# A two-layer conditioned transformer with attention, top-two experts and an MLP

A Trainium2 kernel in raw Bass, and a series of changes to it. Each change is traced through the code, then its result is given.

The kernel runs two transformer layers over B = 2 samples of 512 tokens by 144 channels. Each layer has modulated layer norms and 16-head attention; layer 0 then uses gated experts and layer 1 a plain MLP. The sp queue and the vector, scalar and tensor engines each walk the same stage list SCHED in their own instruction streams, and banks_used assigns each stage its turns on three S_BANKS, which the vector engine empties, and three T_BANKS, which the scalar engine empties. The counters s_full, s_free, t_full and t_free hand banks between the tensor engine and those two engines. The sp queue moves weights, modulation rows, query and key parts and score maxima, and each group of transfers has a semaphore that its readers wait on.

## The kernel

This version passes the check below. Parts that the changes do not touch are left out, as marked.

~~~python
from contextlib import ExitStack
import concourse.bass as bass
from concourse import mybir
F32 = mybir.dt.float32
BF16 = mybir.dt.bfloat16
I32 = mybir.dt.int32
ALU = mybir.AluOpType
ACT = mybir.ActivationFunctionType
AX = mybir.AxisListType
P = 128
B, N, C = 2, 512, 144
NT = N // P
NH, HD = 16, 9
CR = C - P
E, HID = 4, 4 * C
CH = E * HID // P
E2 = E // 2
CHH = CH // 2
CH1 = -(-HID // P)
L = 2
EPS = 1e-6
SCALE = HD ** -0.5
PARTS = 3
PAIRS = PARTS * PARTS * HD
MROW = 96
MPARTS = 2
SROWS = MROW + MPARTS
G = 4
HG = NH // G
UNIT_LEAD = 7
OW = 32
STACK = {0: ((0, 2), (16, 1), (32, 0)), 1: ((49, 1), (65, 0)), 2: ((82, 0),)}
BIAS_ROWS = (48, 81, 98)
ROWS = 99
MASK1, MASK2 = 49, 82
WCOLS = {}
_at = 0
for _name, _n in (("qkv0", 3 * C), ("proj0", C), ("gate", E), ("w1", E * HID),
                  ("qkv1", 3 * C), ("proj1", C), ("fc1", HID)):
    WCOLS[_name] = (_at, _n)
    _at += _n
WN = _at
def schedule():
    s = [("ada", 0, 0), ("lnstat",), ("ln", 0, 0), ("ada", 0, 1), ("ada", 0, 2), ("turn", 0, 0, "a"), ("ln", 0, 1),
         ("qkv", 0, 0), ("turn", 0, 1, "a"), ("qkv", 0, 1), ("ada", 1, 0), ("ada", 1, 1), ("ada", 1, 2)]
    s += [("max", 0, u) for u in range(UNIT_LEAD)]
    for l in range(L):
        n0 = B * l
        after = {(4, 3): [("osplit", l, 0)], (5, 0): [("turn", l, 0, "a")], (5, 1): [("proj", l, 0), ("ln", l, 2)],
                 (6, 3): [("turn", l, 0, "b")]}
        if l == 0:
            after[7, 0] = [("gate", 0)]
        else:
            after[0, 2] = [("turn", l, 1, "a")]
            after[0, 3] = [("qkv", l, 1)]
        for g in range(B * HG):
            for k in range(NT):
                s += [("slot", n0, g, k)] + after.get((g, k), [])
        s += [("tail", n0, 0)]
        if l == 0:
            s += [("fc1", 0, 0, 0, 5), ("tail", n0, 1), ("tail", n0, 2), ("osplit", l, 1), ("fc1", 0, 0, 5, CHH),
                  ("turn", l, 1, "a"), ("fc2", 0, 0, 0), ("proj", l, 1), ("ln", l, 3), ("fc2", 0, 0, 1),
                  ("fc1", 0, 1, 0, CHH), ("turn", l, 1, "b"), ("fc2", 0, 1, 0), ("gate", 1), ("fc2", 0, 1, 1),
                  ("ln", 1, 0), ("fc1", 1, 0, 0, CHH), ("turn", 1, 0, "a"), ("fc2", 1, 0, 0), ("qkv", 1, 0),
                  ("fc2", 1, 0, 1)]
            s += [("fc1", 1, 1, 0, 6), ("max", B, 0), ("fc1", 1, 1, 6, CHH), ("max", B, 1), ("fc2", 1, 1, 0),
                  ("max", B, 2), ("max", B, 3), ("fc2", 1, 1, 1), ("ln", 1, 1), ("max", B, 4), ("max", B, 5),
                  ("max", B, 6)]
        else:
            s += [("mlp1", 0), ("tail", n0, 1), ("tail", n0, 2), ("osplit", l, 1), ("turn", l, 1, "a"),
                  ("proj", l, 1), ("ln", l, 3), ("mlp2", 0), ("turn", l, 1, "b"), ("mlp1", 1), ("mlp2", 1)]
    return s
SCHED = schedule()
LATE0, LATE1 = 10, 6
def unit_of(stage):
    u = stage[2] if stage[0] == "max" else NT * stage[2] + stage[3] + UNIT_LEAD if stage[0] == "slot" else None
    return u if u is not None and u < B * NH else None
def turns_pair(stage):
    if stage[0] not in ("max", "slot"):
        return None
    u = stage[2] if stage[0] == "max" else NT * stage[2] + stage[3] + UNIT_LEAD
    return (NH * stage[1] + u) // 2 - 1 if u % 2 == 0 and 2 <= u <= B * NH else None
def finishes(stage):
    if stage[0] == "slot" and stage[2]:
        return stage[2] - 1, stage[3]
    if stage[0] == "tail":
        return B * HG - 1, stage[2]
    return None, None
def banks_used(stage):
    kind, s, t = stage[0], 0, 0
    if kind == "ada":
        t = B if stage[1:] == (0, 0) else 1
    elif kind == "turn":
        t = 2
    elif kind == "qkv":
        t = 3 + NT // 2
    elif kind == "proj":
        s = NT // 2
    elif kind == "gate":
        s = 1
    elif kind == "fc1":
        t = stage[4] - stage[3]
    elif kind == "fc2":
        s = NT
    elif kind == "mlp1":
        t = CH1
    elif kind == "mlp2":
        s = NT
    if kind == "slot":
        t += G
    u = unit_of(stage)
    if u is not None:
        s += NT
    if turns_pair(stage) is not None:
        t += 1
    if finishes(stage)[1] == 2:
        s += 1
    return s, t
S_AT, T_AT = [0], [0]
# ... lines 120 to 123 left out
WHERE = {}
for _i, _stage in enumerate(SCHED):
    WHERE[_stage] = _i
PAIR_STAGE = [i for i, stage in enumerate(SCHED) if turns_pair(stage) is not None]
def pair_turned(pair):
    return T_AT[PAIR_STAGE[pair] + 1]
def tile_used(i):
    _, l, b, buf = SCHED[i]
    if buf == "b":
        return max(j for j, s in enumerate(SCHED)
                   if j > i and (s[:2] == ("fc1", b) if l == 0 else s == ("mlp1", b)))
    return min(j for j, s in enumerate(SCHED) if j > i and s[0] in ("qkv", "proj"))
BACK_STAGE = [i for i, stage in enumerate(SCHED) if finishes(stage)[1] == 2]
def turned_back(gn):
    return S_AT[BACK_STAGE[gn] + 1]
def scores_ended(n):
    n0, b = n - n % B, n % B
    return T_AT[WHERE[("slot", n0, HG * (b + 1) - 1, NT - 1)]] + G
def hidden_parts(e):
    lo, parts = (e % E2) * HID, []
    while lo < (e % E2 + 1) * HID:
        hi = min((lo // P + 1) * P, (e % E2 + 1) * HID)
        parts.append((lo // P, lo % P, lo % P + hi - lo))
        lo = hi
    return parts
def build(nc, t, out):
    ctx = ExitStack()
    with ctx:
        def sb(name, shape, dt=F32):
            return ctx.enter_context(nc.sbuf_tensor(name, shape, dt))
        def sem(name):
            return ctx.enter_context(nc.semaphore(name))
        banks = [ctx.enter_context(nc.psum_tensor(f"bank{i}", [P, 512], F32)) for i in range(8)]
        S_BANKS, T_BANKS, O_BANKS = banks[0:3], banks[3:6], banks[6:8]
        NS, NTB = len(S_BANKS), len(T_BANKS)
        qk_dram = nc.dram_tensor("qk_parts", (B * L, 2, PARTS, HD * NH, N), BF16, kind="Internal").ap()
        mod_dram = nc.dram_tensor("modulation", (L, 3, B, 2, C), F32, kind="Internal").ap()
        ident = sb("ident", [P, P])
        identb = sb("identb", [P, P], BF16)
        ones = sb("ones", [P, P])
        mask1 = sb("mask1", [P, 1])
        mask2 = sb("mask2", [P, 1])
        before = sb("before", [P, E, E])
# ... lines 167 to 220 left out
        gmax = sb("gmax", [P, NT])
        gex = sb("gex", [P, NT, E])
        gsum = sb("gsum", [P, NT])
        cw = [sb(f"cw{b}", [P, NT, E]) for b in range(B)]
        y = sb("y", [P, NT, C])
        attn = sb("attn", [P, NT, C])
        mod_row = {(l, part): place[0:B, 2 * half:2 * half + 2, :]
                   for l, part, place, half in ((0, 1, y, 0), (0, 2, y, 1), (1, 0, attn, 0), (1, 1, attn, 1),
                                                (1, 2, oN[1], 0))}
        ld_x = [sem(f"ld_x{b}") for b in range(B)]
        ld_c = sem("ld_c")
        ld_ada = [sem(f"ld_ada{l}") for l in range(L)]
        ld_qkv = sem("ld_qkv")
        ld_raw = [sem("ld_raw0"), sem("ld_raw1")]
        ld_w = [sem(f"ld_w{l}") for l in range(L)]
        c_ready = sem("c_ready")
        buf_ready = sem("buf_ready")
        s_full, s_free = sem("s_full"), sem("s_free")
        t_full, t_free = sem("t_full"), sem("t_free")
        silu_exp = sem("silu_exp")
        silu_done = sem("silu_done")
        mod_out = sem("mod_out")
        mod_in = [[sem(f"mod_in{l}{part}") for part in range(3)] for l in range(L)]
        w_split = sem("w_split")
        w_ready = sem("w_ready")
        pool_step = sem("pool_step")
        nat_ready = sem("nat_ready")
        qk_split = sem("qk_split")
        qk_out = [sem(f"qk_out{n}") for n in range(B * L)]
        qk_in = [sem(f"qk_in{n}") for n in range(B * L)]
        m_first = sem("m_first")
        m_split = sem("m_split")
        m_in = [sem(f"m_in{i}") for i in range(4)]
        p_used = sem("p_used")
        o_copied = sem("o_copied")
        x_ready = sem("x_ready")
        logit_ready = sem("logit_ready")
        gate_exp = sem("gate_exp")
        cw_ready = sem("cw_ready")
# ... lines 260 to 263 left out
        def _(sp):
            def row(v):
                return v.rearrange("(a n) -> a n", a=1)
            names = (("L0_cond_w_adaln", "L0_cond_b_adaln"), ("L1_cond_w_ada", "L1_cond_b_ada"))
            for b in range(B):
                sp.dma_start(x[:, b], t["x"][b].rearrange("(t p) c -> p t c", p=P)).then_inc(ld_x[b], 16)
            for l, (w, bias) in enumerate(names):
                sp.dma_start(wada[l], t[w][0:P]).then_inc(ld_ada[l], 16)
                sp.dma_start(wadar[l][0:CR], t[w][P:C]).then_inc(ld_ada[l], 16)
                sp.dma_start(wadar[l][CR:CR + 1], row(t[bias])).then_inc(ld_ada[l], 16)
                if l == 0:
                    sp.dma_start(wqkv[0][:, :], t["L0_cond_w_qkv"][0:P]).then_inc(ld_qkv, 16)
            w2f = t["L0_cond_w2"].rearrange("e h c -> (e h) c").rearrange("(k p) c -> p k c", p=P)
            full = HID // P
            late = [(0, wproj[0][:, :], t["L0_cond_w_proj"][0:P]), (0, wgate[:, :], t["L0_cond_w_gate"][0:P])]
            late += [(0, w1[:, e * HID:(e + 1) * HID], t["L0_cond_w1"][e, 0:P, :]) for e in range(E)]
            for k in range(0, CH, CH // 3):
                late.append((0, w2[:, k * C:(k + CH // 3) * C].rearrange("p (k c) -> p k c", c=C),
                             w2f[:, k:k + CH // 3, :]))
            late += [(0, b2bc[:, :, :], t["L0_cond_b2"].partition_broadcast(P)),
                     (1, wqkv[1][:, :], t["L1_cond_w_qkv"][0:P]),
                     (1, wproj[1][:, :], t["L1_cond_w_proj"][0:P]),
                     (1, wfc1[:, :], t["L1_cond_w_fc1"][0:P]),
                     (1, wfc2[:, 0:full, :], t["L1_cond_w_fc2"][0:full * P].rearrange("(k p) c -> p k c", p=P)),
                     (1, wfc2[0:HID - full * P, full, :], t["L1_cond_w_fc2"][full * P:HID]),
                     (1, bfc2[:, :], t["L1_cond_b_fc2"].partition_broadcast(P))]
            assert len(late) == LATE0 + LATE1
            for i, stage in enumerate(SCHED):
                if stage[0] == "qkv":
                    _, l, b = stage
                    n = B * l + b
                    parts = qk_dram[n]
                    main = (HD - 1) * NH
                    for c, w, r, rows, lo in ((0, 0, 0, main, 0), (1, 1, 0, main, 0),
                                              (2, 0, 0, NH, main), (2, 1, NH, NH, main)):
                        sp.wait_ge(qk_split, 3 * n + c + 1)
                        sp.dma_start(parts[w, :, lo:lo + rows, :].rearrange("i r n -> r i n"),
                                     qkp[n][r:r + rows, c, :, :]).then_inc(qk_out[n], 16)
                    sp.wait_ge(qk_out[n], 4 * 16)
                    if n < B:
                        sp.wait_ge(buf_ready, n + 1)
                    else:
                        sp.wait_ge(t_full, scores_ended(n - B))
                    src = parts[1].rearrange("j (d h) n -> (j d) (h n)", h=NH)
                    sp.dma_start(Ks[b][0:PAIRS, :, :],
                                 src.unsqueeze(0).to_broadcast([PARTS, PARTS * HD, NH * N])).then_inc(qk_in[n], 16)
                    for i_ in range(PARTS):
                        r = HD * PARTS * i_
                        src = parts[0, i_].rearrange("(d h) n -> d (h n)", h=NH)
                        sp.dma_start(Qs[b][r:r + HD * PARTS, :, :],
                                     src.unsqueeze(0).to_broadcast([PARTS, HD, NH * N])).then_inc(qk_in[n], 16)
                if stage[0] == "ada" and stage[1:] != (0, 0):
                    _, l, part = stage
                    sp.wait_ge(t_free, T_AT[i + 1])
                    sp.dma_start(mod_dram[l, part], mod_row[l, part]).then_inc(mod_out, 16)
                    sp.wait_ge(mod_out, 16 * (3 * l + part))
                    sp.dma_start(mod[l][:, :, 2 * part:2 * part + 2, :],
                                 mod_dram[l, part].partition_broadcast(P)).then_inc(mod_in[l][part], 16)
                if stage == ("max", 0, UNIT_LEAD - 1):
                    for l in range(L):
                        for part in range(l == 0, 3):
                            sp.wait_ge(mod_in[l][part], 16)
                if stage[0] == "slot" and late:
                    l, place, source = late.pop(0)
                    sp.dma_start(place, source).then_inc(ld_w[l], 16)
                pair = turns_pair(stage)
                if pair is not None:
                    n, h = 2 * pair // NH, 2 * pair % NH
                    sp.wait_ge(t_free, T_AT[i + 1])
                    if n < B:
                        sp.wait_ge(buf_ready, n + 1)
                    else:
                        sp.wait_ge(t_full, scores_ended(n - B))
                    sp.dma_start(Qs[n % B][MROW:SROWS, h:h + 2, :], mT[:, pair % 2, :]).then_inc(m_in[pair % 4], 16)
        @block.gpsimd
        def _(pool):
            G_ = nc.gpsimd
# ... lines 341 to 344 left out
            def load_raw(name):
# ... lines 346 to 348 left out
                for rows in STACK.values():
                    lo, k = rows[0][0], len(rows)
                    if name == "w1":
                        for e in range(E):
                            src = t[w][e, P:C, :].unsqueeze(0).to_broadcast([k, CR, HID])
                            pool.dma_start(wraw[lo:lo + k * CR, a + e * HID:a + (e + 1) * HID], src).then_inc(done, 16)
                    else:
                        src = t[w][P:C, :].unsqueeze(0).to_broadcast([k, CR, n])
# ... lines 357 to 362 left out
            def link(ins):
                step[0] += 1
                ins.then_inc(pool_step, 1)
                pool.wait_ge(pool_step, step[0])
            def split_weights(a, n):
                raw, stk = wraw[:, a:a + n], wstk[:, a:a + n]
                link(G_.tensor_copy(stk, raw))
                link(G_.tensor_scalar(stk, stk, mask1[0:ROWS, 0:1], 0.0, ALU.mult, ALU.add))
                link(G_.tensor_tensor(raw, raw, stk, ALU.add))
                link(G_.tensor_copy(stk, raw))
                link(G_.tensor_scalar(stk, stk, mask2[0:ROWS, 0:1], 0.0, ALU.mult, ALU.add))
                return G_.tensor_tensor(stk, raw, stk, ALU.add)
# ... lines 375 to 409 left out
        def _(dve):
            V = nc.vector
            step = [0]
            def link(ins):
                step[0] += 1
                ins.then_inc(dve_step, 1)
                dve.wait_ge(dve_step, step[0])
            def take(at):
                dve.wait_ge(s_full, at + 1)
                return S_BANKS[at % NS]
            turn_stages = [i for i, stage in enumerate(SCHED) if stage[0] == "turn"]
            prepared = [0]
            def natural_free():
                if prepared[0]:
                    dve.wait_ge(t_full, T_AT[turn_stages[prepared[0] - 1] + 1])
                prepared[0] += 1
            def split_stack(src):
                col = {part: [r for rows in STACK.values() for r, q in rows if q == part] for part in range(PARTS)}
                at = {part: [stN[:, :, r:r + CR] for r in rows] for part, rows in col.items()}
                yield V.tensor_copy(at[0][0], src)
                V.tensor_copy(at[0][1], at[0][0])
                V.tensor_copy(at[0][2], at[0][0])
                yield V.tensor_tensor(rest[:, :, :], src, at[0][0], ALU.subtract)
                yield V.tensor_copy(at[1][0], rest[:, :, :])
                yield V.tensor_copy(at[1][1], at[1][0])
                V.tensor_tensor(at[2][0], rest[:, :, :], at[1][0], ALU.subtract).then_inc(nat_ready, 1)
            def heads_innermost(l):
                a = WCOLS[f"qkv{l}"][0]
                for src, dst in ((wqkv[l][:, :], wqk[l][:, :]), (wstk[:, a:a + 3 * C], wqk_stk[l][:, :])):
                    for w in range(2):
                        ins = V.tensor_copy(dst[:, w * P:(w + 1) * P].rearrange("p (d h) -> p d h", h=NH),
                                      src[:, w * C:(w + 1) * C].rearrange("p (h d) -> p d h", d=HD)[:, 0:HD - 1, :])
                    ins = V.tensor_copy(dst[:, 2 * P:2 * C], src[:, HD - 1:2 * C:HD])
                ins.then_inc(w_ready, 1)
            def norm_stats(bs):
                for b in range(B)[bs]:
                    for k in range(NT):
                        ins = V.bn_stats(stats[:, b, k, :], x[:, b, k, :])
                yield ins
                for b in range(B)[bs]:
                    for k in range(NT):
                        ins = V.bn_aggr(mv[:, b, k, :], stats[:, b, k, :])
                yield ins
                yield V.tensor_scalar(var[:, bs, :], mv[:, bs, :, 1], EPS, None, ALU.add)
                r, bits = rs[:, bs, :], rs[:, bs, :].bitcast(I32)
                yield V.tensor_single_scalar(bits, var[:, bs, :].bitcast(I32), 1, ALU.arith_shift_right)
                yield V.tensor_scalar(bits, bits, -1.0, float(0x5F3759DF), ALU.mult, ALU.add)
                for _ in range(3):
                    yield V.tensor_tensor(nw[:, bs, 0, :], r, r, ALU.mult)
                    yield V.scalar_tensor_tensor(nw[:, bs, 1, :], nw[:, bs, 0, :], -0.5, var[:, bs, :],
                                                 ALU.mult, ALU.mult)
                    yield V.scalar_tensor_tensor(r, nw[:, bs, 1, :], 1.5, r, ALU.add, ALU.mult)
            def norm_apply(l, b, shift, scale):
                natural_free()
                for k in range(NT):
                    ins = V.scalar_tensor_tensor(hN[:, k, :], x[:, b, k, :], mv[:, b, k, 0:1], mod[l][:, b, scale, :],
                                                 ALU.subtract, ALU.mult)
                yield ins
                for k in range(NT):
                    ins = V.scalar_tensor_tensor(hN[:, k, :], hN[:, k, :], rs[:, b, k:k + 1], mod[l][:, b, shift, :],
                                                 ALU.mult, ALU.add)
                yield ins
                yield from split_stack(hN[:, :, P:C])
            waiting = []
            def advance():
                while waiting:
                    gen, last = waiting[0]
                    if last is not None:
                        dve.wait_ge(dve_step, last)
                    ins = next(gen, None)
                    if ins is not None:
                        step[0] += 1
                        ins.then_inc(dve_step, 1)
                        waiting[0] = (gen, step[0])
                        return
                    waiting.pop(0)
            def finish():
                while waiting:
                    advance()
            def run(gen):
                finish()
                waiting.append((gen, None))
                finish()
            def split_max_first(pair, s_at):
                if pair >= 2:
                    dve.wait_ge(t_full, pair_turned(pair - 2))
                dve.wait_ge(s_free, s_at)
                V.tensor_copy(mpart[:, pair % 2, 0, :], nmax[:, pair % 2, :]).then_inc(m_first, 1)
            def split_max_second(pair):
                dve.wait_ge(m_first, pair + 1)
                V.tensor_tensor(mpart[:, pair % 2, 1, :], nmax[:, pair % 2, :], mpart[:, pair % 2, 0, :],
                                ALU.subtract).then_inc(m_split, 1)
            def gate_rows(l, b, gate, tiles):
                return mod[l][:, b, gate, :].unsqueeze(1).to_broadcast([P, tiles, C])
# ... lines 504 to 507 left out
            for i, stage in enumerate(SCHED):
                kind, s_at = stage[0], S_AT[i]
                if kind == "ada":
                    if stage[1:] == (0, 0):
                        dve.wait_ge(silu_exp, 2)
                        V.tensor_scalar(ex[:, :], ex[:, :], 1.0, None, ALU.add)
                        link(V.tensor_scalar(exr[:, :], exr[:, :], 1.0, None, ALU.add))
# ... lines 515 to 522 left out
                elif kind == "lnstat":
                    for b in range(B):
                        dve.wait_ge(ld_x[b], 16)
                    run(norm_stats(slice(0, B)))
                elif kind == "ln":
                    _, l, which = stage
                    b = which % B
                    if l == 0 and which < B:
                        dve.wait_ge(t_free, T_AT[WHERE[("ada", 0, 0)] + 1])
                    else:
                        for part in range(3):
                            if l or part:
                                dve.wait_ge(mod_in[l][part], 16)
                        waiting.append((norm_stats(slice(b, b + 1)), None))
                    waiting.append((norm_apply(l, b, 3 * (which // B), 3 * (which // B) + 1), None))
                elif kind == "turn":
                    finish()
                    if prepared[0] == 1:
                        dve.wait_ge(ld_qkv, 16)
                        dve.wait_ge(w_split, 1)
                        heads_innermost(0)
                elif kind == "qkv":
# ... lines 545 to 549 left out
                    for part in range(PARTS):
                        for c, rows in ((0, P), (1, P), (2, 2 * NH)):
                            if part == 0:
                                dve.wait_ge(t_free, T_AT[i] + c + 1)
                                ins = V.tensor_tensor(f[0:rows, c, :], f[0:rows, c, :], q[0:rows, c, 0, :], ALU.subtract)
                            else:
                                dve.wait_ge(dve_step, made[c])
                                if part == 1:
                                    ins = V.tensor_copy(q[0:rows, c, 1, :], f[0:rows, c, :])
# ... lines 559 to 566 left out
                    _, l, b = stage
                    finish()
                    natural_free()
                    run(split_stack(oN[b][:, :, P:C]))
                elif kind == "proj":
                    _, l, b = stage
                    dve.wait_ge(mod_in[l][1], 16)
                    for k in range(NT // 2):
                        bank = take(s_at + k)
                        V.tensor_tensor(attn[:, 2 * k:2 * k + 2, :], bank[:, 0:2 * C].rearrange("p (t c) -> p t c", t=2),
                                        gate_rows(l, b, 2, 2), ALU.mult).then_inc(s_free, 1)
                    dve.wait_ge(s_free, s_at + NT // 2)
                    link(V.tensor_tensor(x[:, b], x[:, b], attn[:, :, :], ALU.add))
                elif kind == "gate":
                    b = stage[1]
                    bank = take(s_at)
                    V.tensor_copy(lg[:, :, :], bank[:, 0:NT * E].rearrange("p (t e) -> p t e", e=E)).then_inc(s_free, 1)
                    dve.wait_ge(s_free, s_at + 1)
                    me = lg[:, :, :].unsqueeze(3).to_broadcast([P, NT, E, E])
                    other = lg[:, :, :].unsqueeze(2).to_broadcast([P, NT, E, E])
# ... lines 587 to 594 left out
                    link(V.tensor_reduce(rank[:, :, :], cmp[:, 0], AX.X, ALU.add))
                    dve.wait_ge(gate_exp, b + 1)
                    link(V.scalar_tensor_tensor(gex[:, :, :], rank[:, :, :], 2.0, gex[:, :, :], ALU.is_lt, ALU.mult))
                    link(V.tensor_reduce(gsum[:, :], gex[:, :, :], AX.X, ALU.add))
                    link(V.reciprocal(gsum[:, :], gsum[:, :]))
                    V.tensor_tensor(cw[b][:, :, :], gex[:, :, :], gsum[:, :].unsqueeze(2).to_broadcast([P, NT, E]),
                                    ALU.mult).then_inc(cw_ready, 1)
                elif stage == ("fc1", 0, 1, 0, CHH):
                    dve.wait_ge(ld_w[1], 16 * LATE1)
                    dve.wait_ge(w_split, 4)
                    heads_innermost(1)
                elif kind == "fc2":
                    _, b, half, e2 = stage
                    if half == 0 and e2 == 0:
                        dve.wait_ge(cw_ready, b + 1)
                        dve.wait_ge(ld_w[0], 16 * LATE0)
                        finish()
                        for e in range(E):
                            for k in range(NT):
                                if e == 0:
                                    ins = V.tensor_scalar(y[:, k, :], b2bc[:, 0, :], cw[b][:, k, 0:1], None, ALU.mult)
                                else:
# ... lines 617 to 619 left out
                    e = E2 * half + e2
                    dve.wait_ge(s_free, s_at)
                    for k in range(NT):
                        bank = take(s_at + k)
                        V.scalar_tensor_tensor(y[:, k, :], bank[:, 0:C], cw[b][:, k, e:e + 1], y[:, k, :],
                                               ALU.mult, ALU.add).then_inc(s_free, 1)
                        advance()
                    dve.wait_ge(s_free, S_AT[i + 1])
                    if half and e2:
                        link(V.tensor_tensor(y[:, :, :], y[:, :, :], gate_rows(0, b, 5, NT), ALU.mult))
                        link(V.tensor_tensor(x[:, b], x[:, b], y[:, :, :], ALU.add))
                elif kind == "mlp2":
                    b = stage[1]
                    if b:
                        dve.wait_ge(x_ready, b)
                    for k in range(NT):
                        bank = take(s_at + k)
                        V.tensor_tensor(y[:, k, :], bank[:, 0:C], bfc2[:, :], ALU.add).then_inc(s_free, 1)
                        advance()
                    dve.wait_ge(s_free, S_AT[i + 1])
                    link(V.tensor_tensor(y[:, :, :], y[:, :, :], gate_rows(1, b, 5, NT), ALU.mult))
                    V.tensor_tensor(x[:, b], x[:, b], y[:, :, :], ALU.add).then_inc(x_ready, 1)
                u = unit_of(stage)
                if u is not None:
                    pair, odd = (NH * stage[1] + u) // 2, u % 2
                    half = pair % 2
                    for k in range(NT):
                        bank = take(s_at + k)
                        V.tensor_reduce(nmax[:, half, odd * NT + k:odd * NT + k + 1], bank[:, :], AX.X, ALU.max,
                                        negate=True).then_inc(s_free, 1)
                        if k == 0 and not odd and u:
                            split_max_first(pair - 1, s_at)
# ... lines 652 to 659 left out
                if k == 2:
# ... lines 661 to 665 left out
                    V.tensor_tensor(dst, o[:, :, :, 0:HD], rec[:, :, :].unsqueeze(3).to_broadcast([P, NT, G, HD]),
                                    ALU.mult).then_inc(s_free, 1)
                    dve.wait_ge(s_free, at + 1)
        @block.scalar
        def _(act):
            A = nc.scalar
            last_use = {}
            def take(at):
                act.wait_ge(t_full, at + 1)
                return T_BANKS[at % NTB]
            act.dma_start(cT[:, :], t["cond_1152"][:, 0:P].rearrange("b c -> c b"),
                          allow_slow_non_contiguous=True).then_inc(ld_c, 16)
            act.dma_start(cTr[:, :], t["cond_1152"][:, P:C].rearrange("b c -> c b"),
                          allow_slow_non_contiguous=True).then_inc(ld_c, 16)
            for i, stage in enumerate(SCHED):
                kind, t_at = stage[0], T_AT[i]
                if kind == "ada":
                    _, l, part = stage
                    if stage[1:] == (0, 0):
                        act.wait_ge(ld_c, 32)
                        A.activation(ex[:, :], cT[:, :], ACT.Exp, scale=-1.0).then_inc(silu_exp, 1)
                        A.activation(exr[:, :], cTr[:, :], ACT.Exp, scale=-1.0).then_inc(silu_exp, 1)
                    for j in range(B if stage[1:] == (0, 0) else 1):
                        bank = take(t_at + j)
                        for r in range(2):
                            bias = 1.0 if 2 * part + r in (1, 4) else 0.0
                            cols = slice(r * C, (r + 1) * C)
                            if stage[1:] == (0, 0):
                                ins = A.activation(mod[0][:, j, r, :], bank[:, cols], ACT.Copy, bias=bias)
                            else:
                                ins = A.activation(mod_row[l, part][:, r, :], bank[0:B, cols], ACT.Copy, bias=bias)
                        ins.then_inc(t_free, 1)
                elif kind == "turn":
                    _, l, b, buf = stage
                    key = buf if buf == "a" else (buf, b)
                    if key in last_use:
                        j = last_use[key]
                        if SCHED[j][0] == "proj":
                            act.wait_ge(s_full, S_AT[j + 1])
                        else:
                            act.wait_ge(t_full, T_AT[j + 1])
                    last_use[key] = tile_used(i)
                    bank = take(t_at)
                    A.activation(hT[buf][b][:, :], bank[:, :], ACT.Copy).then_inc(t_free, 1)
                    bank = take(t_at + 1)
                    A.activation(hS[buf][b][:, :], bank[0:ROWS, 0:N // 2].bitcast(BF16), ACT.Copy).then_inc(t_free, 1)
                elif kind == "qkv":
                    _, l, b = stage
# ... lines 714 to 718 left out
                    if n == B + 1:
                        act.wait_ge(s_full, S_AT[WHERE[("fc2", 1, 1, 1)] + 1])
                    for c, rows in ((0, P), (1, P), (2, 2 * NH)):
                        bank = take(t_at + c)
                        A.activation(qkf[n][0:rows, c, :], bank[0:rows, :], ACT.Copy)
                        A.activation(qkp[n][0:rows, c, 0, :], bank[0:rows, :], ACT.Copy).then_inc(t_free, 1)
                    if n < B:
                        act.wait_ge(buf_ready, n + 1)
                    else:
                        act.wait_ge(p_used, NT * HG * (n - 1))
                    for k in range(NT // 2):
                        bank = take(t_at + 3 + k)
                        A.activation(Va[b][:, 2 * k:2 * k + 2, :, 0:HD],
                                     bank[:, 0:2 * C].rearrange("p (t h d) -> p t h d", t=2, d=HD),
                                     ACT.Copy).then_inc(t_free, 1)
                elif kind == "gate":
                    b = stage[1]
# ... lines 736 to 752 left out
                if kind == "slot":
# ... lines 754 to 757 left out
                    for j in range(G):
                        bank = take(t_at + j)
                        if done >= 2 and j == 0:
                            act.wait_ge(p_used, done - 1)
                        A.activation(probs[:, k % 2, j, :], bank[:, :], ACT.Exp, scale=SCALE).then_inc(t_free, 1)
                pair = turns_pair(stage)
                if pair is not None:
# ... lines 765 to 767 left out
                    A.activation(mT[:, pair % 2, :], bank[0:MPARTS * 2 * NT, 0:P // 2].bitcast(BF16), ACT.Copy)\
                        .then_inc(t_free, 1)
                g, k = finishes(stage)
                if k == 1:
                    gn = HG * stage[1] + g
                    act.wait_ge(p_used, NT * (gn + 1))
                    if gn >= 2:
                        act.wait_ge(s_full, turned_back(gn - 2))
                    A.activation(oT[:, gn % 2, :], O_BANKS[gn % 2][:, :], ACT.Copy).then_inc(o_copied, 1)
            for b in range(B):
                act.wait_ge(x_ready, b + 1)
# ... lines 779 to 781 left out
        def _(pe):
            M = nc.tensor
            turns = [0]
            from_attention = set()
            def fill_s(at):
                if at >= NS:
                    pe.wait_ge(s_free, at - NS + 1)
                return S_BANKS[at % NS]
            def fill_t(at):
                if at >= NTB:
                    pe.wait_ge(t_free, at - NTB + 1)
                return T_BANKS[at % NTB]
            def stacked(name, lo, hi):
                a, _ = WCOLS[name]
                return wstk[:, a + lo:a + hi]
            def second(n0, g, k):
                gn = HG * n0 + g
                b, h0 = g // HG, G * (g % HG)
                if k == 0 and gn >= 2:
                    pe.wait_ge(o_copied, gn - 1)
                pe.wait_ge(t_free, T_AT[WHERE[("slot", n0, g, k)]] + G)
                for j in range(G):
                    ins = M.matmul(O_BANKS[gn % 2][OW * j:OW * (j + 1), :], Va[b][:, k, h0 + j, :],
                                   probs[:, k % 2, j, :], start=(k == 0), stop=(k == NT - 1), skip_group_check=True)
                ins.then_inc(p_used, 1)
            for i, stage in enumerate(SCHED):
                kind, s_at, t_at = stage[0], S_AT[i], T_AT[i]
                if kind == "ada":
                    _, l, part = stage
                    pe.wait_ge(silu_done, 1)
                    pe.wait_ge(ld_ada[l], 48)
                    cols = slice(2 * C * part, 2 * C * (part + 1))
                    outs = [(P, siluB[:, b, :], siluBr[:, b, :]) for b in range(B)]
                    if stage[1:] != (0, 0):
                        outs = [(B, siluB[:, :, 0], siluBr[:, :, 0])]
                    for j, (rows, main, others) in enumerate(outs):
                        bank = fill_t(t_at + j)
                        M.matmul(bank[0:rows, 0:2 * C], main, wada[l][:, cols], start=True, stop=False)
                        M.matmul(bank[0:rows, 0:2 * C], others, wadar[l][:, cols], start=False, stop=True)\
                            .then_inc(t_full, 1)
                elif kind == "turn":
                    _, l, b, buf = stage
                    turns[0] += 1
                    if turns[0] == 1:
                        pe.wait_ge(c_ready, 1)
                    pe.wait_ge(nat_ready, turns[0])
                    src = oN[b] if (l, b, buf) in from_attention else hN
                    from_attention.add((l, b, "a"))
                    bank = fill_t(t_at)
                    for k in range(NT):
                        ins = M.transpose(bank[:, k * P:(k + 1) * P], src[:, k, 0:P], ident[:, :])
                    ins.then_inc(t_full, 1)
                    view = fill_t(t_at + 1)[0:ROWS, 0:N // 2].bitcast(BF16)
                    for k in range(NT):
                        ins = M.transpose(view[:, k * P:(k + 1) * P], stN[:, k, 0:ROWS], identb[:, :])
                    ins.then_inc(t_full, 1)
                elif kind == "qkv":
                    _, l, b = stage
                    h, s = hT["a"][b], hS["a"][b]
                    pe.wait_ge(t_free, t_at)
                    pe.wait_ge(w_ready, 1 + l)
                    pe.wait_ge(*((ld_qkv, 16) if l == 0 else (ld_w[1], 16 * LATE1)))
                    name = f"qkv{l}"
                    for c, lo, cols in ((0, 0, P), (1, P, P), (2, 2 * P, 2 * NH)):
                        bank = fill_t(t_at + c)
                        M.matmul(bank[0:cols, :], wqk[l][:, lo:lo + cols], h[:, :], start=True, stop=False)
                        M.matmul(bank[0:cols, :], wqk_stk[l][:, lo:lo + cols], s[:, :],
                                 start=False, stop=True).then_inc(t_full, 1)
                    for k2 in range(NT // 2):
                        bank = fill_t(t_at + 3 + k2)
                        for k in range(2):
# ... lines 853 to 855 left out
                            ins = M.matmul(bank[:, k * C:(k + 1) * C], s[:, at], stacked(name, 2 * C, 3 * C),
                                           start=False, stop=True)
                        ins.then_inc(t_full, 1)
                elif kind == "proj":
                    _, l, b = stage
                    h, s = hT["a"][b], hS["a"][b]
                    pe.wait_ge(t_free, t_at)
                    pe.wait_ge(w_split, 2 if l == 0 else 4)
                    pe.wait_ge(ld_w[l], 16 * (LATE1 if l else LATE0))
                    for k2 in range(NT // 2):
                        bank = fill_s(s_at + k2)
                        for k in range(2):
                            at = slice((2 * k2 + k) * P, (2 * k2 + k + 1) * P)
                            M.matmul(bank[:, k * C:(k + 1) * C], h[:, at], wproj[l][:, :], start=True, stop=False)
                            ins = M.matmul(bank[:, k * C:(k + 1) * C], s[:, at], stacked(f"proj{l}", 0, C),
                                           start=False, stop=True)
                        ins.then_inc(s_full, 1)
                elif kind == "gate":
                    b = stage[1]
                    h, s = hT["b"][b], hS["b"][b]
                    pe.wait_ge(t_free, t_at)
                    bank = fill_s(s_at)
                    for k in range(NT):
# ... lines 879 to 883 left out
                elif kind in ("fc1", "mlp1"):
# ... lines 885 to 887 left out
                    first, last = stage[3:5] if kind == "fc1" else (0, CH1)
                    pe.wait_ge(w_split, 3 if kind == "fc1" else 4)
                    pe.wait_ge(t_free, T_AT[WHERE[("turn", 0 if kind == "fc1" else 1, b, "b")] + 1])
                    for c in range(first, last):
                        rows = P if kind == "fc1" else min(P, HID - c * P)
# ... lines 893 to 895 left out
                        M.matmul(bank[0:rows, :], stacked(name, lo, lo + rows), s[:, :], start=False, stop=True)\
                            .then_inc(t_full, 1)
                elif kind in ("fc2", "mlp2"):
                    b = stage[1]
                    made = max(j for j in range(i) if SCHED[j][0] == ("fc1" if kind == "fc2" else "mlp1"))
                    pe.wait_ge(t_free, T_AT[made + 1])
                    for e in [stage[3]] if kind == "fc2" else [0]:
                        for k in range(NT):
# ... lines 904 to 954 left out
def kernel(**inputs):
# ... lines 956 to 961 left out
    for name, value in inputs.items():
        a = _np.ascontiguousarray(value)
        arrays[f"in_{name}_dram"] = a
        args[name] = nc.dram_tensor(f"in_{name}_dram", a.shape, _mybir.dt.from_np(a.dtype),
                                    kind="ExternalInput").ap()
    out = nc.dram_tensor("out_0_dram", (B, N, C), F32, kind="ExternalOutput").ap()
# ... lines 968 to 971 left out
~~~

## The check

Each version is built for the chip and then run in the instruction-level simulator with its race detector on. The run must end, and the outputs must be finite and agree with the reference within bounds. A version can fail by a data race (a PSUM bank conflict among them), a semaphore race, a deadlock, NaN or inf, wrong values, a read of memory that it has not written, or a refusal by the build. The simulator fills memory that was never written with NaN and refuses most reads of bytes that still belong to an earlier tile.

## Change 1, to the kernel above

~~~diff
--- before.py
+++ after.py
@@ -71,7 +71,6 @@
                   ("proj", l, 1), ("ln", l, 3), ("mlp2", 0), ("turn", l, 1, "b"), ("mlp1", 1), ("mlp2", 1)]
     return s
 SCHED = schedule()
-LATE0, LATE1 = 10, 6
 def unit_of(stage):
     u = stage[2] if stage[0] == "max" else NT * stage[2] + stage[3] + UNIT_LEAD if stage[0] == "slot" else None
     return u if u is not None and u < B * NH else None
@@ -232,7 +231,7 @@
         ld_ada = [sem(f"ld_ada{l}") for l in range(L)]
         ld_qkv = sem("ld_qkv")
         ld_raw = [sem("ld_raw0"), sem("ld_raw1")]
-        ld_w = [sem(f"ld_w{l}") for l in range(L)]
+        ld_w = sem("ld_w")
         c_ready = sem("c_ready")
         buf_ready = sem("buf_ready")
         s_full, s_free = sem("s_full"), sem("s_free")
@@ -273,21 +272,26 @@
                 sp.dma_start(wadar[l][CR:CR + 1], row(t[bias])).then_inc(ld_ada[l], 16)
                 if l == 0:
                     sp.dma_start(wqkv[0][:, :], t["L0_cond_w_qkv"][0:P]).then_inc(ld_qkv, 16)
-            w2f = t["L0_cond_w2"].rearrange("e h c -> (e h) c").rearrange("(k p) c -> p k c", p=P)
-            full = HID // P
-            late = [(0, wproj[0][:, :], t["L0_cond_w_proj"][0:P]), (0, wgate[:, :], t["L0_cond_w_gate"][0:P])]
-            late += [(0, w1[:, e * HID:(e + 1) * HID], t["L0_cond_w1"][e, 0:P, :]) for e in range(E)]
-            for k in range(0, CH, CH // 3):
-                late.append((0, w2[:, k * C:(k + CH // 3) * C].rearrange("p (k c) -> p k c", c=C),
-                             w2f[:, k:k + CH // 3, :]))
-            late += [(0, b2bc[:, :, :], t["L0_cond_b2"].partition_broadcast(P)),
-                     (1, wqkv[1][:, :], t["L1_cond_w_qkv"][0:P]),
-                     (1, wproj[1][:, :], t["L1_cond_w_proj"][0:P]),
-                     (1, wfc1[:, :], t["L1_cond_w_fc1"][0:P]),
-                     (1, wfc2[:, 0:full, :], t["L1_cond_w_fc2"][0:full * P].rearrange("(k p) c -> p k c", p=P)),
-                     (1, wfc2[0:HID - full * P, full, :], t["L1_cond_w_fc2"][full * P:HID]),
-                     (1, bfc2[:, :], t["L1_cond_b_fc2"].partition_broadcast(P))]
-            assert len(late) == LATE0 + LATE1
+            def load_weights():
+                for l in range(L):
+                    for part in range(l == 0, 3):
+                        sp.wait_ge(mod_in[l][part], 16)
+                sp.dma_start(wproj[0][:, :], t["L0_cond_w_proj"][0:P]).then_inc(ld_w, 16)
+                sp.dma_start(wgate[:, :], t["L0_cond_w_gate"][0:P]).then_inc(ld_w, 16)
+                sp.dma_start(w1[:, :].rearrange("c (e h) -> c e h", e=E),
+                             t["L0_cond_w1"][:, 0:P, :].rearrange("e c h -> c e h")).then_inc(ld_w, 16)
+                w2f = t["L0_cond_w2"].rearrange("e h c -> (e h) c")
+                sp.dma_start(w2[:, :].rearrange("p (k c) -> p k c", c=C),
+                             w2f.rearrange("(k p) c -> p k c", p=P)).then_inc(ld_w, 16)
+                sp.dma_start(wqkv[1][:, :], t["L1_cond_w_qkv"][0:P]).then_inc(ld_w, 16)
+                sp.dma_start(wproj[1][:, :], t["L1_cond_w_proj"][0:P]).then_inc(ld_w, 16)
+                sp.dma_start(wfc1[:, :], t["L1_cond_w_fc1"][0:P]).then_inc(ld_w, 16)
+                full = HID // P
+                sp.dma_start(wfc2[:, 0:full, :],
+                             t["L1_cond_w_fc2"][0:full * P].rearrange("(k p) c -> p k c", p=P)).then_inc(ld_w, 16)
+                sp.dma_start(wfc2[0:HID - full * P, full, :], t["L1_cond_w_fc2"][full * P:HID]).then_inc(ld_w, 16)
+                sp.dma_start(b2bc[:, :, :], t["L0_cond_b2"].partition_broadcast(P)).then_inc(ld_w, 16)
+                sp.dma_start(bfc2[:, :], t["L1_cond_b_fc2"].partition_broadcast(P)).then_inc(ld_w, 16)
             for i, stage in enumerate(SCHED):
                 if stage[0] == "qkv":
                     _, l, b = stage
@@ -319,13 +323,8 @@
                     sp.wait_ge(mod_out, 16 * (3 * l + part))
                     sp.dma_start(mod[l][:, :, 2 * part:2 * part + 2, :],
                                  mod_dram[l, part].partition_broadcast(P)).then_inc(mod_in[l][part], 16)
-                if stage == ("max", 0, UNIT_LEAD - 1):
-                    for l in range(L):
-                        for part in range(l == 0, 3):
-                            sp.wait_ge(mod_in[l][part], 16)
-                if stage[0] == "slot" and late:
-                    l, place, source = late.pop(0)
-                    sp.dma_start(place, source).then_inc(ld_w[l], 16)
+                if stage == ("ada", 1, 2):
+                    load_weights()
                 pair = turns_pair(stage)
                 if pair is not None:
                     n, h = 2 * pair // NH, 2 * pair % NH
@@ -570,7 +569,7 @@
                     run(split_stack(oN[b][:, :, P:C]))
                 elif kind == "proj":
                     _, l, b = stage
-                    dve.wait_ge(mod_in[l][1], 16)
+                    dve.wait_ge(mod_in[l][1], 16 * B)
                     for k in range(NT // 2):
                         bank = take(s_at + k)
                         V.tensor_tensor(attn[:, 2 * k:2 * k + 2, :], bank[:, 0:2 * C].rearrange("p (t c) -> p t c", t=2),
@@ -600,14 +599,14 @@
                     V.tensor_tensor(cw[b][:, :, :], gex[:, :, :], gsum[:, :].unsqueeze(2).to_broadcast([P, NT, E]),
                                     ALU.mult).then_inc(cw_ready, 1)
                 elif stage == ("fc1", 0, 1, 0, CHH):
-                    dve.wait_ge(ld_w[1], 16 * LATE1)
+                    dve.wait_ge(ld_w, 16 * 11)
                     dve.wait_ge(w_split, 4)
                     heads_innermost(1)
                 elif kind == "fc2":
                     _, b, half, e2 = stage
                     if half == 0 and e2 == 0:
                         dve.wait_ge(cw_ready, b + 1)
-                        dve.wait_ge(ld_w[0], 16 * LATE0)
+                        dve.wait_ge(ld_w, 16 * 11)
                         finish()
                         for e in range(E):
                             for k in range(NT):
@@ -840,7 +839,7 @@
                     h, s = hT["a"][b], hS["a"][b]
                     pe.wait_ge(t_free, t_at)
                     pe.wait_ge(w_ready, 1 + l)
-                    pe.wait_ge(*((ld_qkv, 16) if l == 0 else (ld_w[1], 16 * LATE1)))
+                    pe.wait_ge(*((ld_qkv, 16) if l == 0 else (ld_w, 16 * 11)))
                     name = f"qkv{l}"
                     for c, lo, cols in ((0, 0, P), (1, P, P), (2, 2 * P, 2 * NH)):
                         bank = fill_t(t_at + c)
@@ -861,7 +860,7 @@
                     h, s = hT["a"][b], hS["a"][b]
                     pe.wait_ge(t_free, t_at)
                     pe.wait_ge(w_split, 2 if l == 0 else 4)
-                    pe.wait_ge(ld_w[l], 16 * (LATE1 if l else LATE0))
+                    pe.wait_ge(ld_w, 16 * 11)
                     for k2 in range(NT // 2):
                         bank = fill_s(s_at + k2)
                         for k in range(2):
~~~

The change issues all the late weight loads together in load_weights after the last ada stage, counts them on one semaphore ld_w, and makes the proj stage wait for 16 * B on mod_in[l][1]. Two things are to be checked: whether the eleven loads supply the ld_w count that every reader waits for, and whether the transfers on mod_in[l][1] reach the value that proj waits for.

`load_weights` holds eleven `sp.dma_start` calls, each with `.then_inc(ld_w, 16)`, so ld_w ends at 176. The four reader waits, two on the vector engine and two on the tensor engine, ask for `16 * 11` = 176. The first place holds.

One line adds to `mod_in[l][1]`, and SCHED holds `("ada", l, 1)` once per layer. That single transfer fills both samples of `mod[l][:, :, 2 * part:2 * part + 2, :]` and adds 16. `dve.wait_ge(mod_in[l][1], 16 * B)` asks for 32, so the vector engine parks at `("proj", 0, 0)`.

Before that stage lie 28 S turns from the max stages, 22 · 4 from slots and 4 from finished groups, so s_free rests at 120. The tensor engine can fill turns 120, 121 and 122, but `fill_s(123)` needs s_free 121. It parks in `("slot", 0, 5, 2)`, t_full stops, the scalar engine parks in `take`, and sp parks on a t_free value that never comes. No parked engine can raise `mod_in[0][1]`: the run deadlocks.

Verdict: it deadlocks.

Result: the version deadlocked.

~~~text
DeadlockException: Deadlock detected!
simulate(): machine quiescent with 36 timeline(s) still parked — deadlock:
  core 0 I-168: parked on SemWait { wait: SyncWait { sync_type: semaphore, id: 114, ant_name: Some("t_free"), wait_mode: sem_ge_imm, wait_value: Some(134), wait_reg: None }, receive_overhead_ns: 0 }
  core 0 I-2288: parked on SemWait { wait: SyncWait { sync_type: semaphore, id: 113, ant_name: Some("t_full"), wait_mode: sem_ge_imm, wait_value: Some(127), wait_reg: None }, receive_overhead_ns: 8 }
  core 0 I-2290: parked on DeviceAcquire { device: Engine { engine: Activation, component: WAIT_STAGE }, role: OTHER, parts: DeviceParts { mask: 65535, mode: 0 } }
  core 0 I-2292: parked on DeviceAcquire { device: Engine { engine: Activation, component: WAIT_STAGE }, role: OTHER, parts: DeviceParts { mask: 65535, mode: 0 } }
[cut]
~~~

## Change 2, to the kernel above

This one passes the check and is taken as given; some later changes start from it.

~~~diff
--- before.py
+++ after.py
@@ -71,7 +71,6 @@
                   ("proj", l, 1), ("ln", l, 3), ("mlp2", 0), ("turn", l, 1, "b"), ("mlp1", 1), ("mlp2", 1)]
     return s
 SCHED = schedule()
-LATE0, LATE1 = 10, 6
 def unit_of(stage):
     u = stage[2] if stage[0] == "max" else NT * stage[2] + stage[3] + UNIT_LEAD if stage[0] == "slot" else None
     return u if u is not None and u < B * NH else None
@@ -232,7 +231,7 @@
         ld_ada = [sem(f"ld_ada{l}") for l in range(L)]
         ld_qkv = sem("ld_qkv")
         ld_raw = [sem("ld_raw0"), sem("ld_raw1")]
-        ld_w = [sem(f"ld_w{l}") for l in range(L)]
+        ld_w = sem("ld_w")
         c_ready = sem("c_ready")
         buf_ready = sem("buf_ready")
         s_full, s_free = sem("s_full"), sem("s_free")
@@ -273,21 +272,26 @@
                 sp.dma_start(wadar[l][CR:CR + 1], row(t[bias])).then_inc(ld_ada[l], 16)
                 if l == 0:
                     sp.dma_start(wqkv[0][:, :], t["L0_cond_w_qkv"][0:P]).then_inc(ld_qkv, 16)
-            w2f = t["L0_cond_w2"].rearrange("e h c -> (e h) c").rearrange("(k p) c -> p k c", p=P)
-            full = HID // P
-            late = [(0, wproj[0][:, :], t["L0_cond_w_proj"][0:P]), (0, wgate[:, :], t["L0_cond_w_gate"][0:P])]
-            late += [(0, w1[:, e * HID:(e + 1) * HID], t["L0_cond_w1"][e, 0:P, :]) for e in range(E)]
-            for k in range(0, CH, CH // 3):
-                late.append((0, w2[:, k * C:(k + CH // 3) * C].rearrange("p (k c) -> p k c", c=C),
-                             w2f[:, k:k + CH // 3, :]))
-            late += [(0, b2bc[:, :, :], t["L0_cond_b2"].partition_broadcast(P)),
-                     (1, wqkv[1][:, :], t["L1_cond_w_qkv"][0:P]),
-                     (1, wproj[1][:, :], t["L1_cond_w_proj"][0:P]),
-                     (1, wfc1[:, :], t["L1_cond_w_fc1"][0:P]),
-                     (1, wfc2[:, 0:full, :], t["L1_cond_w_fc2"][0:full * P].rearrange("(k p) c -> p k c", p=P)),
-                     (1, wfc2[0:HID - full * P, full, :], t["L1_cond_w_fc2"][full * P:HID]),
-                     (1, bfc2[:, :], t["L1_cond_b_fc2"].partition_broadcast(P))]
-            assert len(late) == LATE0 + LATE1
+            def load_weights():
+                for l in range(L):
+                    for part in range(l == 0, 3):
+                        sp.wait_ge(mod_in[l][part], 16)
+                sp.dma_start(wproj[0][:, :], t["L0_cond_w_proj"][0:P]).then_inc(ld_w, 16)
+                sp.dma_start(wgate[:, :], t["L0_cond_w_gate"][0:P]).then_inc(ld_w, 16)
+                sp.dma_start(w1[:, :].rearrange("c (e h) -> c e h", e=E),
+                             t["L0_cond_w1"][:, 0:P, :].rearrange("e c h -> c e h")).then_inc(ld_w, 16)
+                w2f = t["L0_cond_w2"].rearrange("e h c -> (e h) c")
+                sp.dma_start(w2[:, :].rearrange("p (k c) -> p k c", c=C),
+                             w2f.rearrange("(k p) c -> p k c", p=P)).then_inc(ld_w, 16)
+                sp.dma_start(wqkv[1][:, :], t["L1_cond_w_qkv"][0:P]).then_inc(ld_w, 16)
+                sp.dma_start(wproj[1][:, :], t["L1_cond_w_proj"][0:P]).then_inc(ld_w, 16)
+                sp.dma_start(wfc1[:, :], t["L1_cond_w_fc1"][0:P]).then_inc(ld_w, 16)
+                full = HID // P
+                sp.dma_start(wfc2[:, 0:full, :],
+                             t["L1_cond_w_fc2"][0:full * P].rearrange("(k p) c -> p k c", p=P)).then_inc(ld_w, 16)
+                sp.dma_start(wfc2[0:HID - full * P, full, :], t["L1_cond_w_fc2"][full * P:HID]).then_inc(ld_w, 16)
+                sp.dma_start(b2bc[:, :, :], t["L0_cond_b2"].partition_broadcast(P)).then_inc(ld_w, 16)
+                sp.dma_start(bfc2[:, :], t["L1_cond_b_fc2"].partition_broadcast(P)).then_inc(ld_w, 16)
             for i, stage in enumerate(SCHED):
                 if stage[0] == "qkv":
                     _, l, b = stage
@@ -319,13 +323,8 @@
                     sp.wait_ge(mod_out, 16 * (3 * l + part))
                     sp.dma_start(mod[l][:, :, 2 * part:2 * part + 2, :],
                                  mod_dram[l, part].partition_broadcast(P)).then_inc(mod_in[l][part], 16)
-                if stage == ("max", 0, UNIT_LEAD - 1):
-                    for l in range(L):
-                        for part in range(l == 0, 3):
-                            sp.wait_ge(mod_in[l][part], 16)
-                if stage[0] == "slot" and late:
-                    l, place, source = late.pop(0)
-                    sp.dma_start(place, source).then_inc(ld_w[l], 16)
+                if stage == ("ada", 1, 2):
+                    load_weights()
                 pair = turns_pair(stage)
                 if pair is not None:
                     n, h = 2 * pair // NH, 2 * pair % NH
@@ -600,14 +599,14 @@
                     V.tensor_tensor(cw[b][:, :, :], gex[:, :, :], gsum[:, :].unsqueeze(2).to_broadcast([P, NT, E]),
                                     ALU.mult).then_inc(cw_ready, 1)
                 elif stage == ("fc1", 0, 1, 0, CHH):
-                    dve.wait_ge(ld_w[1], 16 * LATE1)
+                    dve.wait_ge(ld_w, 16 * 11)
                     dve.wait_ge(w_split, 4)
                     heads_innermost(1)
                 elif kind == "fc2":
                     _, b, half, e2 = stage
                     if half == 0 and e2 == 0:
                         dve.wait_ge(cw_ready, b + 1)
-                        dve.wait_ge(ld_w[0], 16 * LATE0)
+                        dve.wait_ge(ld_w, 16 * 11)
                         finish()
                         for e in range(E):
                             for k in range(NT):
@@ -840,7 +839,7 @@
                     h, s = hT["a"][b], hS["a"][b]
                     pe.wait_ge(t_free, t_at)
                     pe.wait_ge(w_ready, 1 + l)
-                    pe.wait_ge(*((ld_qkv, 16) if l == 0 else (ld_w[1], 16 * LATE1)))
+                    pe.wait_ge(*((ld_qkv, 16) if l == 0 else (ld_w, 16 * 11)))
                     name = f"qkv{l}"
                     for c, lo, cols in ((0, 0, P), (1, P, P), (2, 2 * P, 2 * NH)):
                         bank = fill_t(t_at + c)
@@ -861,7 +860,7 @@
                     h, s = hT["a"][b], hS["a"][b]
                     pe.wait_ge(t_free, t_at)
                     pe.wait_ge(w_split, 2 if l == 0 else 4)
-                    pe.wait_ge(ld_w[l], 16 * (LATE1 if l else LATE0))
+                    pe.wait_ge(ld_w, 16 * 11)
                     for k2 in range(NT // 2):
                         bank = fill_s(s_at + k2)
                         for k in range(2):
~~~

## Change 3, on top of change 2

~~~diff
--- before.py
+++ after.py
@@ -275,7 +275,7 @@
             def load_weights():
                 for l in range(L):
                     for part in range(l == 0, 3):
-                        sp.wait_ge(mod_in[l][part], 16)
+                        sp.wait_ge(mod_in[l][part], 16 * B)
                 sp.dma_start(wproj[0][:, :], t["L0_cond_w_proj"][0:P]).then_inc(ld_w, 16)
                 sp.dma_start(wgate[:, :], t["L0_cond_w_gate"][0:P]).then_inc(ld_w, 16)
                 sp.dma_start(w1[:, :].rearrange("c (e h) -> c e h", e=E),
~~~

The change raises the value that load_weights waits for on each mod_in[l][part] from 16 to 16 * B. Two things are to be checked: whether the transfers issued before load_weights bring each of these semaphores to that value, and whether no engine needs a transfer queued on sp behind load_weights before those waits can be met.

`range(l == 0, 3)` gives five waits: `mod_in[0][1]`, `mod_in[0][2]` and the three of layer 1. SCHED holds each `("ada", l, part)` once, and at that stage sp issues one transfer with `.then_inc(mod_in[l][part], 16)`. Both samples travel in that transfer, since its destination is `mod[l][:, :, 2 * part:2 * part + 2, :]`. Each semaphore therefore stops at 16, and `16 * B` is 32. sp parks at its first wait, on `mod_in[0][1]`.

sp issues in program order, so everything behind that wait stays unissued, including the eleven ld_w loads and all m_in transfers, beginning with pair 0 at `("max", 0, 2)`, which should fill `Qs` rows `MROW:SROWS`. ld_w stays at 0, so the tensor engine can get no further than `pe.wait_ge(ld_w, 16 * 11)` in `("proj", 0, 0)`.

With the tensor engine held, s_full and t_full stop, and the vector and scalar engines can get no further than the `take` of the next unfilled bank. The transfers that would free the tensor engine stand behind the wait on sp, and that wait has no increment left to come: a deadlock.

Verdict: it deadlocks.

Result: the version deadlocked.

~~~text
DeadlockException: Deadlock detected!
simulate(): machine quiescent with 9 timeline(s) still parked — deadlock:
  Core 0: SP is stuck at I-112 (EventSemaphore, just before kernel.py:279): mod_in01 (Sem119) is 16 and must be >= 32. Everything found on this core that adds to it has run; SP I-64 (DMACopy, kernel.py:324) is the last in program order.
  Core 0: PL is stuck at I-5260 (EventSemaphore, just after kernel.py:373): barrier_Pool_Activation_PE_DVE_SP_gather (Sem96) is 0 and must be >= 4. ACT I-5251 (Drain, just after kernel.py:778) would add 1, but comes 520 instructions after I-2034, where ACT is stuck; 3 more instructions would add to it.
[cut]
~~~

## Change 4, to the kernel above

~~~diff
--- before.py
+++ after.py
@@ -685,15 +685,11 @@
                         act.wait_ge(ld_c, 32)
                         A.activation(ex[:, :], cT[:, :], ACT.Exp, scale=-1.0).then_inc(silu_exp, 1)
                         A.activation(exr[:, :], cTr[:, :], ACT.Exp, scale=-1.0).then_inc(silu_exp, 1)
-                    for j in range(B if stage[1:] == (0, 0) else 1):
-                        bank = take(t_at + j)
+                    for b in range(B):
+                        bank = take(t_at + b)
                         for r in range(2):
-                            bias = 1.0 if 2 * part + r in (1, 4) else 0.0
-                            cols = slice(r * C, (r + 1) * C)
-                            if stage[1:] == (0, 0):
-                                ins = A.activation(mod[0][:, j, r, :], bank[:, cols], ACT.Copy, bias=bias)
-                            else:
-                                ins = A.activation(mod_row[l, part][:, r, :], bank[0:B, cols], ACT.Copy, bias=bias)
+                            ins = A.activation(mod[l][:, b, 2 * part + r, :], bank[:, r * C:(r + 1) * C], ACT.Copy,
+                                               bias=1.0 if 2 * part + r in (1, 4) else 0.0)
                         ins.then_inc(t_free, 1)
                 elif kind == "turn":
                     _, l, b, buf = stage
@@ -811,13 +807,10 @@
                     pe.wait_ge(silu_done, 1)
                     pe.wait_ge(ld_ada[l], 48)
                     cols = slice(2 * C * part, 2 * C * (part + 1))
-                    outs = [(P, siluB[:, b, :], siluBr[:, b, :]) for b in range(B)]
-                    if stage[1:] != (0, 0):
-                        outs = [(B, siluB[:, :, 0], siluBr[:, :, 0])]
-                    for j, (rows, main, others) in enumerate(outs):
-                        bank = fill_t(t_at + j)
-                        M.matmul(bank[0:rows, 0:2 * C], main, wada[l][:, cols], start=True, stop=False)
-                        M.matmul(bank[0:rows, 0:2 * C], others, wadar[l][:, cols], start=False, stop=True)\
+                    for b in range(B):
+                        bank = fill_t(t_at + b)
+                        M.matmul(bank[:, 0:2 * C], siluB[:, b, :], wada[l][:, cols], start=True, stop=False)
+                        M.matmul(bank[:, 0:2 * C], siluBr[:, b, :], wadar[l][:, cols], start=False, stop=True)\
                             .then_inc(t_full, 1)
                 elif kind == "turn":
                     _, l, b, buf = stage
~~~

The change makes every ada stage compute B broadcast banks on the tensor engine and copy them straight into mod[l] on the scalar engine. Two things are to be checked: whether banks_used reserves as many T_BANKS turns as each ada stage now takes, and whether mod_row holds written values when sp copies it through mod_dram into mod.

banks_used still says `t = B if stage[1:] == (0, 0) else 1`, which reserves T turns 0 and 1 for `("ada", 0, 0)`, 2 for `("ada", 0, 1)` and 3 for `("ada", 0, 2)`. The new loops run `for b in range(B)`, so `("ada", 0, 1)` takes turns 2 and 3 and `("ada", 0, 2)` takes 3 and 4. Turn 3 is filled twice in `T_BANKS[0]` behind the same condition, t_free 1, so the second fill is not ordered behind the read of the first. The reservation is wrong.

`mod_row[0, 1]` is `y[0:B, 0:2, :]`. The removed activation was what filled it; the scalar engine now writes `mod[l]`. sp still waits for t_free 3 and issues `sp.dma_start(mod_dram[l, part], mod_row[l, part])`. The printed writes of `y` belong to fc2 and mlp2, many stages later, so the transfer reads unwritten memory.

The wait in front of this fault is met first: t_free is 3 once turn 2 is copied, before the scalar engine copies the contested turn 3. A chip would carry stale bytes into `mod`.

Verdict: it reads memory that it has not written, or goes out of bounds.

Result: the version read memory that it had not written, or went out of bounds.

~~~text
RuntimeError: Attempt to read data for sbuf tensor y (id: 74) accessed memory that's uninitialized
~~~

## Change 5, on top of change 2

~~~diff
--- before.py
+++ after.py
@@ -88,7 +88,7 @@
 def banks_used(stage):
     kind, s, t = stage[0], 0, 0
     if kind == "ada":
-        t = B if stage[1:] == (0, 0) else 1
+        t = B
     elif kind == "turn":
         t = 2
     elif kind == "qkv":
@@ -156,7 +156,6 @@
         S_BANKS, T_BANKS, O_BANKS = banks[0:3], banks[3:6], banks[6:8]
         NS, NTB = len(S_BANKS), len(T_BANKS)
         qk_dram = nc.dram_tensor("qk_parts", (B * L, 2, PARTS, HD * NH, N), BF16, kind="Internal").ap()
-        mod_dram = nc.dram_tensor("modulation", (L, 3, B, 2, C), F32, kind="Internal").ap()
         ident = sb("ident", [P, P])
         identb = sb("identb", [P, P], BF16)
         ones = sb("ones", [P, P])
@@ -223,9 +222,6 @@
         cw = [sb(f"cw{b}", [P, NT, E]) for b in range(B)]
         y = sb("y", [P, NT, C])
         attn = sb("attn", [P, NT, C])
-        mod_row = {(l, part): place[0:B, 2 * half:2 * half + 2, :]
-                   for l, part, place, half in ((0, 1, y, 0), (0, 2, y, 1), (1, 0, attn, 0), (1, 1, attn, 1),
-                                                (1, 2, oN[1], 0))}
         ld_x = [sem(f"ld_x{b}") for b in range(B)]
         ld_c = sem("ld_c")
         ld_ada = [sem(f"ld_ada{l}") for l in range(L)]
@@ -238,8 +234,6 @@
         t_full, t_free = sem("t_full"), sem("t_free")
         silu_exp = sem("silu_exp")
         silu_done = sem("silu_done")
-        mod_out = sem("mod_out")
-        mod_in = [[sem(f"mod_in{l}{part}") for part in range(3)] for l in range(L)]
         w_split = sem("w_split")
         w_ready = sem("w_ready")
         pool_step = sem("pool_step")
@@ -273,9 +267,7 @@
                 if l == 0:
                     sp.dma_start(wqkv[0][:, :], t["L0_cond_w_qkv"][0:P]).then_inc(ld_qkv, 16)
             def load_weights():
-                for l in range(L):
-                    for part in range(l == 0, 3):
-                        sp.wait_ge(mod_in[l][part], 16)
+                sp.wait_ge(t_full, T_AT[WHERE[("ada", 1, 2)] + 1])
                 sp.dma_start(wproj[0][:, :], t["L0_cond_w_proj"][0:P]).then_inc(ld_w, 16)
                 sp.dma_start(wgate[:, :], t["L0_cond_w_gate"][0:P]).then_inc(ld_w, 16)
                 sp.dma_start(w1[:, :].rearrange("c (e h) -> c e h", e=E),
@@ -316,13 +308,6 @@
                         src = parts[0, i_].rearrange("(d h) n -> d (h n)", h=NH)
                         sp.dma_start(Qs[b][r:r + HD * PARTS, :, :],
                                      src.unsqueeze(0).to_broadcast([PARTS, HD, NH * N])).then_inc(qk_in[n], 16)
-                if stage[0] == "ada" and stage[1:] != (0, 0):
-                    _, l, part = stage
-                    sp.wait_ge(t_free, T_AT[i + 1])
-                    sp.dma_start(mod_dram[l, part], mod_row[l, part]).then_inc(mod_out, 16)
-                    sp.wait_ge(mod_out, 16 * (3 * l + part))
-                    sp.dma_start(mod[l][:, :, 2 * part:2 * part + 2, :],
-                                 mod_dram[l, part].partition_broadcast(P)).then_inc(mod_in[l][part], 16)
                 if stage == ("ada", 1, 2):
                     load_weights()
                 pair = turns_pair(stage)
@@ -529,9 +514,8 @@
                     if l == 0 and which < B:
                         dve.wait_ge(t_free, T_AT[WHERE[("ada", 0, 0)] + 1])
                     else:
-                        for part in range(3):
-                            if l or part:
-                                dve.wait_ge(mod_in[l][part], 16)
+                        if l == 0:
+                            dve.wait_ge(t_free, T_AT[WHERE[("ada", 0, 2)] + 1])
                         waiting.append((norm_stats(slice(b, b + 1)), None))
                     waiting.append((norm_apply(l, b, 3 * (which // B), 3 * (which // B) + 1), None))
                 elif kind == "turn":
@@ -569,7 +553,6 @@
                     run(split_stack(oN[b][:, :, P:C]))
                 elif kind == "proj":
                     _, l, b = stage
-                    dve.wait_ge(mod_in[l][1], 16)
                     for k in range(NT // 2):
                         bank = take(s_at + k)
                         V.tensor_tensor(attn[:, 2 * k:2 * k + 2, :], bank[:, 0:2 * C].rearrange("p (t c) -> p t c", t=2),
@@ -684,15 +667,11 @@
                         act.wait_ge(ld_c, 32)
                         A.activation(ex[:, :], cT[:, :], ACT.Exp, scale=-1.0).then_inc(silu_exp, 1)
                         A.activation(exr[:, :], cTr[:, :], ACT.Exp, scale=-1.0).then_inc(silu_exp, 1)
-                    for j in range(B if stage[1:] == (0, 0) else 1):
-                        bank = take(t_at + j)
+                    for b in range(B):
+                        bank = take(t_at + b)
                         for r in range(2):
-                            bias = 1.0 if 2 * part + r in (1, 4) else 0.0
-                            cols = slice(r * C, (r + 1) * C)
-                            if stage[1:] == (0, 0):
-                                ins = A.activation(mod[0][:, j, r, :], bank[:, cols], ACT.Copy, bias=bias)
-                            else:
-                                ins = A.activation(mod_row[l, part][:, r, :], bank[0:B, cols], ACT.Copy, bias=bias)
+                            ins = A.activation(mod[l][:, b, 2 * part + r, :], bank[:, r * C:(r + 1) * C], ACT.Copy,
+                                               bias=1.0 if 2 * part + r in (1, 4) else 0.0)
                         ins.then_inc(t_free, 1)
                 elif kind == "turn":
                     _, l, b, buf = stage
@@ -810,13 +789,10 @@
                     pe.wait_ge(silu_done, 1)
                     pe.wait_ge(ld_ada[l], 48)
                     cols = slice(2 * C * part, 2 * C * (part + 1))
-                    outs = [(P, siluB[:, b, :], siluBr[:, b, :]) for b in range(B)]
-                    if stage[1:] != (0, 0):
-                        outs = [(B, siluB[:, :, 0], siluBr[:, :, 0])]
-                    for j, (rows, main, others) in enumerate(outs):
-                        bank = fill_t(t_at + j)
-                        M.matmul(bank[0:rows, 0:2 * C], main, wada[l][:, cols], start=True, stop=False)
-                        M.matmul(bank[0:rows, 0:2 * C], others, wadar[l][:, cols], start=False, stop=True)\
+                    for b in range(B):
+                        bank = fill_t(t_at + b)
+                        M.matmul(bank[:, 0:2 * C], siluB[:, b, :], wada[l][:, cols], start=True, stop=False)
+                        M.matmul(bank[:, 0:2 * C], siluBr[:, b, :], wadar[l][:, cols], start=False, stop=True)\
                             .then_inc(t_full, 1)
                 elif kind == "turn":
                     _, l, b, buf = stage
~~~

The change computes the modulation of every ada stage in B banks, writes it directly into mod, and removes mod_row, mod_dram, mod_out and mod_in. Two things are to be checked: whether every vector-engine read of mod is ordered behind the scalar engine's writes by the remaining waits, and whether the t_full wait in load_weights covers the last use of the memory that the weights overwrite.

With `t = B`, the ada stages own T turns 0 to 5 for layer 0 and 20 to 25 for layer 1, and each turn's two copies into `mod` end in one t_free increment. The first two layer-0 norms wait for t_free 2 and read rows 0 and 1; the next two wait for 6 and read rows 3 and 4. In `("proj", 0, 0)` the vector engine's `take` needs s_full from matmuls issued after `pe.wait_ge(t_free, t_at)`, with t_at = 130. All 26 early turns are then copied, so row 2 is written. The layer-1 norms and the row-5 gates come later in the vector stream, behind that same `take`. Every read is ordered.

`load_weights` waits for t_full 26, one increment per turn. The Trainium skill, page "TensorE: Matmul & The Clock Gate", states that matmuls complete in program order, so 26 ends every read of `wada` and `wadar`. `mod_row` is gone, so no modulation transfer out of `y`, `attn` or `oN[1]` remains. Turn 25 needs t_free 23 and `ld_ada[1]`, whose loads sp issued at its start, so the wait is met.

Verdict: it passes the check.

Result: the version passed the check.

## Change 6, on top of change 5

~~~diff
--- before.py
+++ after.py
@@ -42,8 +42,9 @@
 WN = _at
 def schedule():
     s = [("ada", 0, 0), ("lnstat",), ("ln", 0, 0), ("ada", 0, 1), ("ada", 0, 2), ("turn", 0, 0, "a"), ("ln", 0, 1),
-         ("qkv", 0, 0), ("turn", 0, 1, "a"), ("qkv", 0, 1), ("ada", 1, 0), ("ada", 1, 1), ("ada", 1, 2)]
-    s += [("max", 0, u) for u in range(UNIT_LEAD)]
+         ("qkv", 0, 0), ("turn", 0, 1, "a"), ("qkv", 0, 1)]
+    for u in range(UNIT_LEAD):
+        s += [("max", 0, u)] + ([("ada", 1, u)] if u < 3 else [])
     for l in range(L):
         n0 = B * l
         after = {(4, 3): [("osplit", l, 0)], (5, 0): [("turn", l, 0, "a")], (5, 1): [("proj", l, 0), ("ln", l, 2)],
@@ -156,6 +157,7 @@
         S_BANKS, T_BANKS, O_BANKS = banks[0:3], banks[3:6], banks[6:8]
         NS, NTB = len(S_BANKS), len(T_BANKS)
         qk_dram = nc.dram_tensor("qk_parts", (B * L, 2, PARTS, HD * NH, N), BF16, kind="Internal").ap()
+        m_dram = nc.dram_tensor("maxima", (B * L * NH // 2, MPARTS, 2 * NT, P), BF16, kind="Internal").ap()
         ident = sb("ident", [P, P])
         identb = sb("identb", [P, P], BF16)
         ones = sb("ones", [P, P])
@@ -243,6 +245,7 @@
         qk_in = [sem(f"qk_in{n}") for n in range(B * L)]
         m_first = sem("m_first")
         m_split = sem("m_split")
+        m_out = sem("m_out")
         m_in = [sem(f"m_in{i}") for i in range(4)]
         p_used = sem("p_used")
         o_copied = sem("o_copied")
~~~

The change places the three ada stages of layer 1 after the first three max stages and declares m_dram and m_out, which nothing uses yet. Two things are to be checked: whether the waits derived from T_AT, the one in load_weights included, can all be met in the new stage order, and whether the kernel builds and runs with the two unused declarations.

`("qkv", 0, 1)` ends with T turn 19. Then `("ada", 1, 0)` has turns 20 and 21, `("ada", 1, 1)` 22 and 23, pair 0 in `("max", 0, 2)` 24, `("ada", 1, 2)` 25 and 26, and pairs 1 and 2 have 27 and 28. The first slot starts at 29, as in the version it starts from, so later T_AT values stand, including the 130 at `("proj", 0, 0)` that orders the layer-1 `mod` reads.

`load_weights` now waits for t_full 27. Turn 24 needs pair 0's `mpart`, made from units 0 and 1 after `split_max_first` waits for s_free 8, the vector engine's own count; `fill_t(26)` needs t_free 24. sp has already issued both qkv stages' transfers and pair 0's m_in, and none of these steps waits on ld_w. The wait is met, after the last ada matmul.

`m_dram` is an Internal tensor of 32 · 2 · 8 · 128 bf16 values, 131072 bytes of HBM. With `m_out` the printed list holds 43 semaphores; the Trainium skill, page "Trainium Architecture — The Big Picture", gives 256. Neither adds an instruction, so both build.

Verdict: it passes the check.

Result: the version passed the check.
